# Retimed schedule positions in the attention pipeline: second-layer final projection, load, second projection, and the stack loads of both layers

A Trainium2 kernel in raw Bass, reviewed for correctness before it was run.

## The reference

~~~python
import numpy as np
import jax
import jax.numpy as jnp
def _softmax(x, axis=-1):
    return jax.nn.softmax(x, axis=axis)
def _gelu(x):
    return jax.nn.gelu(x, approximate=True)
def _silu(x):
    return jax.nn.silu(x)
def _sigmoid(x):
    return jax.nn.sigmoid(x)
def _layernorm(x, axis=-1, eps=1e-05):
    m = jnp.mean(x, axis=axis, keepdims=True)
    v = jnp.var(x, axis=axis, keepdims=True)
    return (x - m) / jnp.sqrt(v + eps)
def _scatter_add(tgt, idx, src, axis=0):
    return tgt.at[idx].add(src)
def _segment_sum(src, seg, n):
    return jax.ops.segment_sum(src, seg, n)
kernel_name = 'mk_seq_preln_d2_jaxref_r4_dcb6ec'
def setup_inputs(seed: int=0):
    np.random.seed(seed)
    _w = jnp.asarray
    def _L0_attn_setup():
        import jax, jax.numpy as jnp
        import numpy as np
        B, T, D, H = (4, 512, 256, 16)
        HEAD_DIM = D // H
        LOCAL_WINDOW = 128
        def _rotate_half(t):
            t1, t2 = jnp.split(t, 2, axis=-1)
            return jnp.concatenate([-t2, t1], axis=-1)
        def _apply_rope(q, k):
            Tq, d = (q.shape[2], q.shape[3])
            half = d // 2
            theta = 1.0 / 10000.0 ** (jnp.arange(half, dtype=jnp.float32) / half)
            pos = jnp.arange(Tq, dtype=jnp.float32)
            freqs = pos[:, None] * theta[None, :]
            freqs = jnp.concatenate([freqs, freqs], axis=-1)
            cos = jnp.cos(freqs)[None, None]
            sin = jnp.sin(freqs)[None, None]
            q = q * cos + _rotate_half(q) * sin
            k = k * cos + _rotate_half(k) * sin
            return (q, k)
        key = jax.random.key(seed)
        k1, k2, k3 = jax.random.split(key, 3)
        x = jax.random.normal(k1, (B, T, D), dtype=jnp.float32)
        Wqkv = jax.random.normal(k2, (D, 3 * D), dtype=jnp.float32) * 0.02
        Wout = jax.random.normal(k3, (D, D), dtype=jnp.float32) * 0.02
        return {'x': x, 'Wqkv': Wqkv, 'Wout': Wout}
    _L0_attn_in = _L0_attn_setup()
    def _L0_ffn_setup():
        import jax, jax.numpy as jnp
        import numpy as np
        D, H, N, K = (256, 512, 8, 2)
        B, S = (4, 512)
        key = jax.random.key(seed)
        ks = jax.random.split(key, 4)
        x = jax.random.normal(ks[0], (B, S, D), dtype=jnp.float32)
        Wr = jax.random.normal(ks[1], (N, D), dtype=jnp.float32) / np.sqrt(D)
        br = jnp.zeros((N,), jnp.float32)
        Wl1 = jax.random.normal(ks[2], (N, D, 2 * H), dtype=jnp.float32) / np.sqrt(D)
        bl1 = jnp.zeros((N, 2 * H), jnp.float32)
        Wl2 = jax.random.normal(ks[3], (N, H, D), dtype=jnp.float32) / np.sqrt(H)
        bl2 = jnp.zeros((N, D), jnp.float32)
        biases_N = jnp.zeros((N,), jnp.float32)
        return {'x': x, 'Wr': Wr, 'br': br, 'Wl1': Wl1, 'bl1': bl1, 'Wl2': Wl2, 'bl2': bl2, 'biases_N': biases_N}
    _L0_ffn_in = _L0_ffn_setup()
    def _L1_attn_setup():
        import jax, jax.numpy as jnp
        import numpy as np
        import math
        NUM_HEADS = 16
        DIM = 256
        DH = DIM // NUM_HEADS
        THETA = 10000.0
        SCALE_BASE = 512.0
        def _rotate_half(x):
            x = x.reshape(*x.shape[:-1], -1, 2)
            x1, x2 = (x[..., 0], x[..., 1])
            return jnp.stack((-x2, x1), axis=-1).reshape(*x1.shape[:-1], -1)
        def _xpos_rotate(q, k):
            s = q.shape[2]
            t = jnp.arange(s, dtype=jnp.float32)
            inv_freq = 1.0 / THETA ** (jnp.arange(0, DH, 2, dtype=jnp.float32) / DH)
            freqs = t[:, None] * inv_freq[None, :]
            freqs = jnp.repeat(freqs, 2, axis=-1)
            cos, sin = (jnp.cos(freqs), jnp.sin(freqs))
            base = (jnp.arange(0, DH, 2, dtype=jnp.float32) + 0.4 * DH) / (1.4 * DH)
            power = (t - s // 2) / SCALE_BASE
            scale = base[None, :] ** power[:, None]
            scale = jnp.concatenate((scale, scale), axis=-1)
            q = q * cos * scale + _rotate_half(q) * sin * scale
            inv_scale = 1.0 / scale
            k = k * cos * inv_scale + _rotate_half(k) * sin * inv_scale
            return (q, k)
        key = jax.random.key(seed)
        ks = jax.random.split(key, 5)
        b, s = (2, 512)
        w_scale = DIM ** (-0.5)
        return {'x': jax.random.normal(ks[0], (b, s, DIM), jnp.float32), 'Wq': jax.random.normal(ks[1], (DIM, DIM), jnp.float32) * w_scale, 'bq': jnp.zeros((DIM,), jnp.float32), 'Wk': jax.random.normal(ks[2], (DIM, DIM), jnp.float32) * w_scale, 'bk': jnp.zeros((DIM,), jnp.float32), 'Wv': jax.random.normal(ks[3], (DIM, DIM), jnp.float32) * w_scale, 'bv': jnp.zeros((DIM,), jnp.float32), 'Wo': jax.random.normal(ks[4], (DIM, DIM), jnp.float32) * w_scale, 'bo': jnp.zeros((DIM,), jnp.float32)}
    _L1_attn_in = _L1_attn_setup()
    def _L1_ffn_setup():
        import jax, jax.numpy as jnp
        import numpy as np
        EPS = 1e-05
        @jax.custom_vjp
        def ste_quantize(w):
            scale = jnp.maximum(jnp.mean(jnp.abs(w)), EPS)
            return jnp.clip(jnp.round(w / scale), -1.0, 1.0)
        def _ste_fwd(w):
            return (ste_quantize(w), None)
        def _ste_bwd(_, g):
            return (g,)
        ste_quantize.defvjp(_ste_fwd, _ste_bwd)
        key = jax.random.key(seed)
        k1, k2 = jax.random.split(key)
        x = jax.random.normal(k1, (8, 2048, 256), dtype=jnp.float32)
        weight = jax.random.normal(k2, (256, 256), dtype=jnp.float32) * 0.02
        return {'x': x, 'weight': weight}
    _L1_ffn_in = _L1_ffn_setup()
    _d = {'L0_attn_x': _L0_attn_in['x'], 'L0_attn_Wqkv': _L0_attn_in['Wqkv'], 'L0_attn_Wout': _L0_attn_in['Wout'], 'L0_ffn_Wr': _L0_ffn_in['Wr'], 'L0_ffn_br': _L0_ffn_in['br'], 'L0_ffn_Wl1': _L0_ffn_in['Wl1'], 'L0_ffn_bl1': _L0_ffn_in['bl1'], 'L0_ffn_Wl2': _L0_ffn_in['Wl2'], 'L0_ffn_bl2': _L0_ffn_in['bl2'], 'L0_ffn_biases_N': _L0_ffn_in['biases_N'], 'L1_attn_Wq': _L1_attn_in['Wq'], 'L1_attn_bq': _L1_attn_in['bq'], 'L1_attn_Wk': _L1_attn_in['Wk'], 'L1_attn_bk': _L1_attn_in['bk'], 'L1_attn_Wv': _L1_attn_in['Wv'], 'L1_attn_bv': _L1_attn_in['bv'], 'L1_attn_Wo': _L1_attn_in['Wo'], 'L1_attn_bo': _L1_attn_in['bo'], 'L1_ffn_weight': _L1_ffn_in['weight']}
    _x0 = _d['L0_attn_x']
    _d['L0_attn_x'] = jax.random.normal(jax.random.fold_in(jax.random.key(seed), 1), (16, 512, 256), dtype=_x0.dtype)
    del _x0
    return _d
def reference(L0_attn_x, L0_attn_Wqkv, L0_attn_Wout, L0_ffn_Wr, L0_ffn_br, L0_ffn_Wl1, L0_ffn_bl1, L0_ffn_Wl2, L0_ffn_bl2, L0_ffn_biases_N, L1_attn_Wq, L1_attn_bq, L1_attn_Wk, L1_attn_bk, L1_attn_Wv, L1_attn_bv, L1_attn_Wo, L1_attn_bo, L1_ffn_weight):
    def _L0_attn_ref(x, Wqkv, Wout):
        import jax, jax.numpy as jnp
        import numpy as np
        B, T, D, H = (4, 512, 256, 16)
        HEAD_DIM = D // H
        LOCAL_WINDOW = 128
        def _rotate_half(t):
            t1, t2 = jnp.split(t, 2, axis=-1)
            return jnp.concatenate([-t2, t1], axis=-1)
        def _apply_rope(q, k):
            Tq, d = (q.shape[2], q.shape[3])
            half = d // 2
            theta = 1.0 / 10000.0 ** (jnp.arange(half, dtype=jnp.float32) / half)
            pos = jnp.arange(Tq, dtype=jnp.float32)
            freqs = pos[:, None] * theta[None, :]
            freqs = jnp.concatenate([freqs, freqs], axis=-1)
            cos = jnp.cos(freqs)[None, None]
            sin = jnp.sin(freqs)[None, None]
            q = q * cos + _rotate_half(q) * sin
            k = k * cos + _rotate_half(k) * sin
            return (q, k)
        Bx, Tx, C = x.shape
        h, d, w = (H, HEAD_DIM, LOCAL_WINDOW)
        qkv = x @ Wqkv
        q, k, v = jnp.split(qkv, 3, axis=-1)
        q = q.reshape(Bx, Tx, h, d).transpose(0, 2, 1, 3)
        k = k.reshape(Bx, Tx, h, d).transpose(0, 2, 1, 3)
        v = v.reshape(Bx, Tx, h, d).transpose(0, 2, 1, 3)
        q, k = _apply_rope(q, k)
        idx = jnp.arange(Tx)
        dist = idx[None, :] - idx[:, None]
        allowed = (dist <= 0) & (dist >= -(w - 1))
        scores = jnp.einsum('bhqd,bhkd->bhqk', q, k) / jnp.sqrt(jnp.float32(d))
        scores = jnp.where(allowed[None, None], scores, -jnp.inf)
        weights = jax.nn.softmax(scores, axis=-1)
        out = jnp.einsum('bhqk,bhkd->bhqd', weights, v)
        out = out.transpose(0, 2, 1, 3).reshape(Bx, Tx, C)
        return out @ Wout
    def _L0_ffn_ref(x, Wr, br, Wl1, bl1, Wl2, bl2, biases_N):
        import jax, jax.numpy as jnp
        import numpy as np
        D, H, N, K = (256, 512, 8, 2)
        B, S = (4, 512)
        Bb, Ss, Dd = x.shape
        scores_BSN = jnp.einsum('bsd,nd->bsn', x, Wr) + br
        w_BSN = jax.nn.softmax(scores_BSN, axis=-1)
        _, idx_BSK = jax.lax.top_k(scores_BSN + biases_N[None, None, :], K)
        val_BSK = jnp.take_along_axis(w_BSN, idx_BSK, axis=-1)
        val_BSK = val_BSK / jnp.sum(val_BSK, axis=-1, keepdims=True)
        M = Bb * Ss
        x_MD = x.reshape(M, Dd)
        idx_MK = idx_BSK.reshape(M, K)
        val_MK = val_BSK.reshape(M, K)
        h_NM2H = jnp.einsum('md,ndh->nmh', x_MD, Wl1) + bl1[:, None, :]
        a_NMH, b_NMH = (h_NM2H[..., :H], h_NM2H[..., H:])
        y_NMD = jnp.einsum('nmh,nhd->nmd', jax.nn.silu(a_NMH) * b_NMH, Wl2) + bl2[:, None, :]
        ew_MN = jnp.zeros((M, N), x.dtype)
        ew_MN = ew_MN.at[jnp.arange(M)[:, None], idx_MK].set(val_MK)
        y_MD = jnp.einsum('mn,nmd->md', ew_MN, y_NMD)
        return y_MD.reshape(Bb, Ss, Dd)
    def _L1_attn_ref(x, Wq, bq, Wk, bk, Wv, bv, Wo, bo):
        import jax, jax.numpy as jnp
        import numpy as np
        import math
        NUM_HEADS = 16
        DIM = 256
        DH = DIM // NUM_HEADS
        THETA = 10000.0
        SCALE_BASE = 512.0
        def _rotate_half(x):
            x = x.reshape(*x.shape[:-1], -1, 2)
            x1, x2 = (x[..., 0], x[..., 1])
            return jnp.stack((-x2, x1), axis=-1).reshape(*x1.shape[:-1], -1)
        def _xpos_rotate(q, k):
            s = q.shape[2]
            t = jnp.arange(s, dtype=jnp.float32)
            inv_freq = 1.0 / THETA ** (jnp.arange(0, DH, 2, dtype=jnp.float32) / DH)
            freqs = t[:, None] * inv_freq[None, :]
            freqs = jnp.repeat(freqs, 2, axis=-1)
            cos, sin = (jnp.cos(freqs), jnp.sin(freqs))
            base = (jnp.arange(0, DH, 2, dtype=jnp.float32) + 0.4 * DH) / (1.4 * DH)
            power = (t - s // 2) / SCALE_BASE
            scale = base[None, :] ** power[:, None]
            scale = jnp.concatenate((scale, scale), axis=-1)
            q = q * cos * scale + _rotate_half(q) * sin * scale
            inv_scale = 1.0 / scale
            k = k * cos * inv_scale + _rotate_half(k) * sin * inv_scale
            return (q, k)
        b, s, _ = x.shape
        def split_heads(t):
            return t.reshape(b, s, NUM_HEADS, DH).transpose(0, 2, 1, 3)
        q_mat = split_heads(x @ Wq.T + bq)
        k_mat = split_heads(x @ Wv.T + bv)
        v_mat = split_heads(x @ Wk.T + bk)
        q_mat, k_mat = _xpos_rotate(q_mat, k_mat)
        scores = jnp.einsum('bhqd,bhkd->bhqk', q_mat, k_mat) / math.sqrt(DH * NUM_HEADS)
        causal = jnp.tril(jnp.ones((s, s), dtype=bool))
        scores = jnp.where(causal[None, None], scores, -jnp.inf)
        weights = jax.nn.softmax(scores, axis=-1)
        inter = jnp.einsum('bhqk,bhkd->bhqd', weights, v_mat)
        inter = inter.transpose(0, 2, 1, 3).reshape(b, s, DIM)
        return inter @ Wo.T + bo
    def _L1_ffn_ref(x, weight):
        import jax, jax.numpy as jnp
        import numpy as np
        EPS = 1e-05
        @jax.custom_vjp
        def ste_quantize(w):
            scale = jnp.maximum(jnp.mean(jnp.abs(w)), EPS)
            return jnp.clip(jnp.round(w / scale), -1.0, 1.0)
        def _ste_fwd(w):
            return (ste_quantize(w), None)
        def _ste_bwd(_, g):
            return (g,)
        ste_quantize.defvjp(_ste_fwd, _ste_bwd)
        w_ternary = ste_quantize(weight)
        scale = jnp.maximum(jnp.mean(jnp.abs(weight)), EPS)
        return jnp.einsum('bsi,oi->bso', x, w_ternary * scale)
    x = L0_attn_x
    x = x + _L0_attn_ref(_layernorm(x, axis=-1), L0_attn_Wqkv, L0_attn_Wout)
    x = x + _L0_ffn_ref(_layernorm(x, axis=-1), L0_ffn_Wr, L0_ffn_br, L0_ffn_Wl1, L0_ffn_bl1, L0_ffn_Wl2, L0_ffn_bl2, L0_ffn_biases_N)
    x = x + _L1_attn_ref(_layernorm(x, axis=-1), L1_attn_Wq, L1_attn_bq, L1_attn_Wk, L1_attn_bk, L1_attn_Wv, L1_attn_bv, L1_attn_Wo, L1_attn_bo)
    x = x + _L1_ffn_ref(_layernorm(x, axis=-1), L1_ffn_weight)
    return x
_drawn_inputs = setup_inputs
def setup_inputs(seed=0):
    import zlib
    import numpy as np
    out = dict(_drawn_inputs(seed))
    spreads = {'L0_ffn_br': (0.0, 0.1),
     'L0_ffn_bl1': (0.0, 0.1),
     'L0_ffn_bl2': (0.0, 0.1),
     'L0_ffn_biases_N': (0.0, 0.1),
     'L1_attn_bq': (0.0, 2.0),
     'L1_attn_bk': (0.0, 0.1),
     'L1_attn_bv': (0.0, 2.0),
     'L1_attn_bo': (0.0, 0.1)}
    factors = {}
    for name, (base, spread) in spreads.items():
        noise = np.random.default_rng([zlib.crc32(name.encode()), seed]).standard_normal(out[name].shape)
        drawn = base * np.exp(spread * noise) if base else spread * noise
        out[name] = jnp.asarray(drawn.astype(out[name].dtype))
    for name, factor in factors.items():
        out[name] = (out[name] * factor).astype(out[name].dtype)
    return out
~~~

## The kernel before

This version passed the check below.

Parts that the change does not touch are left out, as marked.

~~~python
import numpy as np
import concourse.bass as bass
from concourse import mybir
from contextlib import ExitStack
F32 = mybir.dt.float32
F32R = mybir.dt.float32r
BF16 = mybir.dt.bfloat16
I32 = mybir.dt.int32
ALU = mybir.AluOpType
ACT = mybir.ActivationFunctionType
AX = mybir.AxisListType
B, T, D = 16, 512, 256
P = 128
NT = T // P
KC = D // P
H, DH = 16, 16
HG = 4
NG = H // HG
NE, FF = 8, 512
EPS = 1e-5
WINDOW = 128
MASKED = -1e30
STORED = (((0, 3), (0, 2), (0, 1)), ((0, 1), (0, 1), (0, 1), (1, 1), (1, 1), (2, 1)))
STORED_AT = ((0, 3, 5), (0, 1, 2, 3, 4, 5))
NR = 6
VW = DH + 1
RING = 4
ROWS = NR * DH
AUG = ROWS + 2
class Seq:
    def __init__(self, pair, c):
        self.pair, self.c = pair, c
    def __add__(self, n):
        return Seq(self.pair, self.c + n)
    @property
    def slot(self):
        return self.c % 2
    def index(self):
        return self.c if self.pair is None else self.pair * 2 + self.c
    def count(self, per_seq, n=0):
        rest = self.c * per_seq + n
        return max(rest, 0) if self.pair is None else self.pair * (2 * per_seq) + rest
    def slot_count(self, per_use):
        rest = (self.c // 2 + 1) * per_use
        return max(rest, 0) if self.pair is None else self.pair * per_use + rest
def fresh(engine):
    engine.get_value_cache().nocache = True
def bank_steps(first, width):
    out = []
    for b in range(NT):
        w = width(b)
        per = 512 // w
        out += [(b, h, per, first(b), w) for h in range(0, HG, per)]
    return out
def merged(lists):
    out = []
    for items in lists:
        out += items
    return [step for _, _, step in sorted((pos, n, step) for n, (pos, step) in enumerate(out))]
def counted(order, kinds):
    return {st: n for n, st in enumerate(st for st in order if st[0] in kinds)}
held = {}
def attention(nc, name, *args):
    held["attention"] = (name,) + args
def pipeline(nc, name, x_in, x_out, w_all, w_out, tables, biases, window, scale, consts, routed, mixed, ternary_w):
    ident_d, identb_d, masks_d = consts
    if window:
        s_steps = bank_steps(lambda b: max(0, b - 1) * P, lambda b: min(2, b + 1) * P)
        t_steps = bank_steps(lambda b: b * P, lambda b: min(2, NT - b) * P)
    else:
        s_steps = bank_steps(lambda b: 0, lambda b: (b + 1) * P)
        t_steps = bank_steps(lambda b: b * P, lambda b: (NT - b) * P)
    NSG = len(s_steps)
    NS = NSG * NG
    p_width = [w for b, h, per, q0, w in t_steps if h == 0]
    NTAB = tables.shape[0]
    parts_d = nc.dram_tensor(f"{name}_parts_dram", [2, 2, NR, 2, P, T], BF16, kind="Internal").ap()
    def main_steps(i):
        units = [(g, b) for g in range(NG) for b in range(NT)]
        t_of = {b: [k for k, st in enumerate(t_steps) if st[0] == b] for b in range(NT)}
        def scores(u):
            return [(t_steps[k][2] * t_steps[k][4] + 256, ("T", i, u[0], k)) for k in t_of[u[1]]]
        timed = scores(units[0])
        for n, u in enumerate(units):
            nxt = scores(units[n + 1]) if n + 1 < len(units) else []
            timed += nxt[:1] + [(4 * p_width[u[1]], ("PV", i) + u)] + nxt[1:]
        total, at, out = sum(c for c, _ in timed), 0, []
        for c, st in timed:
            out.append(((at + c / 2) / total, st))
            at += c
        return out
    def turn(i):
        s, m, o = i + 1, i + 2, i - 1
        out = []
        if 0 <= i < B:
            out += [(0.05, ("minus", i, 1, 0)), (0.19, ("minus", i, 1, 1))]
            main = main_steps(i)
            out += main
            done = {st[2]: pos for pos, st in main if st[0] == "PV" and st[3] == NT - 1}
            for g in range(NG):
                out.append((done[g] + 0.001, ("sums", i, g)))
                if g < NG - 1:
                    out += [(done[g] + 0.035, ("flip", i, g)), (done[g] + 0.055, ("scale", i, g))]
        if 0 <= o < B:
            out += [(0.02, ("flip", o, NG - 1)), (0.04, ("scale", o, NG - 1)), (0.08, ("back", o, 0)),
                    (0.105, ("back", o, 1)), (0.13, ("out", o, 0)), (0.15, ("out", o, 1)), (0.155, ("add", o, 0)),
                    (0.175, ("add", o, 1))]
            out += [(0.185 + 0.015 * t, ("stats2", o, t)) for t in range(NT)] + [(0.235, ("aggr2", o))]
            if routed:
                out += [(0.28 + 0.02 * t, ("norm2", o, t)) for t in range(NT)]
                out += [(0.18, ("y", o)), (0.54, ("turn2", o, 0)), (0.56, ("turn2", o, 1)), (0.64, ("score", o)),
                        (0.736, ("exp2", o)), (0.842, ("place", o))]
                out += [(0.70 + 0.0142 * k, ("gates", o, k)) for k in range(20)]
            else:
                out += [(0.255 + 0.015 * t, ("norm2", o, t)) for t in range(NT)]
                out += [(0.33, ("turn2", o, 0)), (0.345, ("turn2", o, 1)), (0.39, ("last", o, 0)), (0.405, ("last", o, 1)),
                        (0.42, ("final", o, 0)), (0.435, ("final", o, 1)), (0.44, ("y", o))]
        if routed and 0 <= i - 2 < B:
            out += [(0.20 + 0.055 * k, ("scatter", i - 2, k)) for k in range(2 * NT)]
        if routed:
            for j, at in ((2 * i, 0.14), (2 * i + 1, 0.40)):
                if 0 <= j < NE * NW // WCOLS:
                    out += [(at, ("fetch", j)), (at + 0.16, ("high", j)), (at + 0.17, ("rest", j)), (at + 0.20, ("keep", j))]
            if i == B:
                out.append((0.03, ("pads",)))
        if 0 <= s < B:
            lo, hi = 0.03, 0.97
            out += [(lo + (hi - lo) * (k + 0.5) / NS, ("S", s, k // NSG, k % NSG)) for k in range(NS)]
            out += [(0.01, ("v", s)), (0.035, ("vcopy", s, 0)), (0.055, ("vcopy", s, 1)), (0.575 if mixed else 0.505, ("minus", s, 0, 0)), (0.68, ("minus", s, 0, 1))]
        for n, back in ((m, 1), (m + 1, 0)):
            if not 0 <= n < B or n == m and m and not mixed:
                continue
            if mixed:
                steps = [(0.455, ("load", n)), (1.07, ("aggr", n))]
                for t in range(NT):
                    steps += [(0.60 + 0.02 * t, ("gather", n, 0, t)), (0.76 + 0.03 * t, ("mix", n, 0, t)),
                              (0.78 + 0.03 * t, ("gather", n, 1, t)), (0.91 + 0.025 * t, ("mix", n, 1, t)),
                              (1.0 + 0.015 * t, ("stats", n, t))]
            else:
                steps = [(0.55, ("load", n)), (0.88, ("aggr", n))] + [(0.80 + 0.02 * t, ("stats", n, t)) for t in range(NT)]
            out += [(at - back, st) for at, st in steps if n == 0 and back or n and int(at) == back]
        if biases and 0 <= m < B:
            out.append((0.70, ("shift", m)))
        if biases and m == 0:
            out.append((0.22, ("bias",)))
        if mixed and s == 0:
            out.append((0.0, ("quantise",)))
        if 0 <= m < B:
            out += [(0.12 + 0.015 * t if mixed else 0.125 + 0.015 * t, ("norm", m, t)) for t in range(NT)]
            out += [(0.205, ("turn", m, 0)), (0.22, ("turn", m, 1))]
            for a in range(2):
                p = 0.265 + 0.18 * a if mixed else 0.27 + 0.13 * a
                out += [(p, ("project", m, a)), (p + 0.04, ("rope", m, a, 0)), (p + 0.065, ("rope", m, a, 1)),
                        (p + 0.15, ("part", m, a, 0)), (p + 0.21, ("part", m, a, 1)), (p + 0.27, ("store", m, a))]
            out += [(0.72 + 0.04 * g, ("stack", m, g)) for g in range(NG - 1)] + [(1.0, ("stack", m, NG - 1))]
        return out
    order = []
    for i in range(-2, B + 2):
        order += merged([turn(i)])
    bank_use = counted([st for st in order if not (st[0] in ("turn", "out", "turn2", "last") and st[2])],
                       ("v", "turn", "project", "out", "turn2", "score", "last"))
    flip_use = counted([st for st in order if st[0] != "minus" or st[3]], ("flip", "back", "minus"))
    exps_before = {st: sum(other[0] == "T" for other in order[:n]) for n, st in enumerate(order) if st[0] == "scatter"}
    ctx = ExitStack()
    with ctx:
        def sb(n, shape, dt=F32):
            return ctx.enter_context(nc.sbuf_tensor(f"{name}_{n}", shape, dt))
        semaphores = []
        def give_back():
            nc.clear_and_free_semaphores(semaphores)
            nc.all_engine_barrier()
        ctx.callback(give_back)
        def sem(n):
            semaphores.append(nc.alloc_semaphore(name=f"{name}_{n}"))
            return semaphores[-1]
        bank = [ctx.enter_context(nc.psum_tensor(f"{name}_bank{i}", [P, 512], F32)) for i in range(8)]
        WB, SB_, TB_, PVB, TRB = bank[0:2], bank[2:4], bank[4:6], bank[6], bank[7]
        wh = sb("wh", [P, KC, 3 * D], F32R)
        wl = sb("wl", [P, KC, 3 * D], F32R)
        wo = sb("wo", [P, KC, D])
        tab = sb("tab", [P, NTAB, T])
        ident = sb("ident", [P, P])
        identb = sb("identb", [P, P], BF16)
        mask = sb("mask", [P, 2, 512], BF16)
        smask = sb("smask", [P, 512], BF16)
        junk = sb("junk", [P, 2, 512], BF16)
        if biases:
            bqk = sb("bqk", [P, 4])
            boa = sb("boa", [P, D])
        power = sb("power", [P, NT])
        xt = [sb(f"xt{i}", [P, NT, D]) for i in range(RING)]
        xn = sb("xn", [P, NT, D])
        stats, stats2 = (sb(f"stats{i}", [P, NT, 6]) for i in range(2))
        mv, mv2 = (sb(f"mv{i}", [P, NT, 2]) for i in range(2))
        ve, ve2 = (sb(f"ve{i}", [P, NT]) for i in range(2))
        rstd, rstd2 = (sb(f"rstd{i}", [P, NT]) for i in range(2))
        lean, lean2 = (sb(f"lean{i}", [P, NT]) for i in range(2))
        shift, shift2 = (sb(f"shift{i}", [P, NT]) for i in range(2))
        xh = sb("xh", [P, KC, T], F32R)
        xl = sb("xl", [P, KC, T], F32R)
        rt = sb("rt", [P, 4, T])
        qk = sb("qk", [P, 2, 2, T])
        parts = sb("parts", [P, 2, 3, 2, T], BF16)
        qst = [sb(f"qst{i}", [AUG, H, T], BF16) for i in range(2)]
        kst = [sb(f"kst{i}", [AUG, H, T], BF16) for i in range(2)]
        va = [sb(f"va{i}", [P, NT, H * VW + 32 - VW]) for i in range(2)]
        nmax = sb("nmax", [P, NT, H])
        nparts = [sb(f"nparts{i}", [P, NT, 2, H // 2], BF16) for i in range(2)]
        nmt = [sb(f"nmt{i}", [H, T], BF16) for i in range(2)]
        pr = [sb(f"pr{b}", [P, HG, p_width[b]]) for b in range(NT)]
        ou = sb("ou", [P, T])
        rec = [sb(f"rec{i}", [P, NT, HG]) for i in range(2)]
        on = sb("on", [P, NT, D])
        ot = sb("ot", [P, KC, T])
        bvc = ot[:, 0, 0:KC * P].rearrange("p (c n) -> p c n", c=KC)
        bob = ot[:, 1, 0:D]
        all_ones = ot[:, 1, D:D + P]
        if routed:
            xs, wr_d, br_d, bn_d, below_d, before_d, choice, ws_d, w1_d, w2_d, starts_d, kept = routed
            gate, place, expert, taken = choice
            rn, row, tile_tab, per_expert, yrow, scattered, padded = kept
            ws = sb("ws", [P, 2, WCOLS])
            starts = sb("starts", [P, NE + NE * NE + TILES + NJ])
            base = sb("base", [P, 2, B * NT])
            below = sb("below", [P, NE, NE])
            before = sb("before", [P, P], BF16)
            ones = sb("ones", [P, P], BF16)
            numbers = sb("numbers", [P, NE])
            wr = sb("wr", [P, KC, NE])
            brb = sb("brb", [P, NE])
            bnb = sb("bnb", [P, NE])
            sc = sb("sc", [P, NT, NE])
            bs = sb("bs", [P, NT, NE])
            ex = sb("ex", [P, NT, NE])
            gt = sb("gt", [P, NT, NE, NE])
            ge = sb("ge", [P, NT, NE, NE])
            rank = sb("rank", [P, NT, NE])
            red = sb("red", [P, 4, NT])
            hot = sb("hot", [P, 2, NT, NE])
            picked = sb("picked", [P, 3, 2, NT, NE])
            weight = sb("weight", [P, 2, NT])
            spot = sb("spot", [P, 2, NT])
            who = sb("who", [P, 2, NT])
            chosen = sb("chosen", [P, NT, NE], BF16)
            pos = sb("pos", [P, NT, NE])
        if mixed:
            ys, gate_d, yrow_d = mixed
            gate = sb("gate", [P, 2, B * NT])
            yrow = sb("yrow", [P, 2, B * NT], I32)
            yg = sb("yg", [P, NT, D])
            tern = sb("tern", [P, KC, D])
            factor = sb("factor", [P, 1])
        const_loaded, ident_loaded, index_loaded, w_loaded, ones_loaded = (
            sem(n) for n in ("const_loaded", "ident_loaded", "index_loaded", "w_loaded", "ones_loaded"))
        wh_done, wl_done, fills, ones_done, set_done, bias_step, tern_step = (
            sem(n) for n in ("wh_done", "wl_done", "fills", "ones_done", "set_done", "bias_step", "tern_step"))
        w_raw = rt[:, :, :].rearrange("p n t -> p (n t)")[:, 0:KC * 3 * D].rearrange("p (c n) -> p c n", c=KC)
        loads = [(tab[:, :, :], tables.rearrange("n p t -> p n t")),
                 (identb[:, :], identb_d), (mask[:, :, :], masks_d[:, 2:4, :]),
                 (smask[:, T - 2 * P if window else T - P:T], masks_d[:, 0 if window else 1, 0:2 * P if window else P])]
        by_group = w_out.rearrange("(j p) g n -> j p g n", j=HG)
        for g in range(NG):
            loads.append((wo[g % 2 * HG * DH:(g % 2 + 1) * HG * DH, g // 2, :], by_group[:, 0:DH, g, :]))
        if routed:
            loads += [(below[:, :, :], below_d.partition_broadcast(P)), (before[:, :], before_d),
                      (wr[:, :, :], wr_d), (brb[:, :], br_d.partition_broadcast(P)),
                      (bnb[:, :], bn_d.partition_broadcast(P)), (starts[:, :], starts_d.partition_broadcast(P))]
        if mixed:
            tw, tq = on[:, 0:KC, :], on[:, KC:2 * KC, :]
            inverse, rowsum = (mv2[:, :, :].rearrange("p t n -> p (t n)")[:, n:n + 1] for n in range(2))
            loads.append((tw, ternary_w.rearrange("(c p) n -> p c n", p=P)))
        if biases:
            bq2, bv2, bo2 = biases
            loads += [(bqk[:, :], bq2), (bob, bo2.partition_broadcast(P))]
            loads += [(bvc[:, c, 0:1], bv2[c * P:(c + 1) * P].unsqueeze(1)) for c in range(KC)]
        x_loaded = [sem(f"x_loaded{i}") for i in range(RING)]
        parts_stored = [sem(f"parts_stored{i}") for i in range(2)]
        stack_loaded = [[sem(f"stack_loaded{i}{g}") for g in range(NG)] for i in range(2)]
        nmax_loaded = [[sem(f"nmax_loaded{i}{half}") for half in range(2)] for i in range(2)]
        y_stored = [sem(f"y_stored{i}") for i in range(RING)]
        stats_done, stats2_done = sem("stats_done"), sem("stats2_done")
        var_done, var2_done = sem("var_done"), sem("var2_done")
        ve_done, ve2_done = sem("ve_done"), sem("ve2_done")
        rstd_done, rstd2_done = sem("rstd_done"), sem("rstd2_done")
        shift_done, shift2_done = sem("shift_done"), sem("shift2_done")
        xn_done, xn2_done = sem("xn_done"), sem("xn2_done")
        shifted = sem("shifted")
        exped = sem("exped")
        chosen_done = sem("chosen_done")
        gates_step = sem("gates_step")
        rows_done = sem("rows_done")
        counted_rows = sem("counted_rows")
        ws_loaded, high_done, rest_done, ws_stored = (sem(n) for n in ("ws_loaded", "high_done", "rest_done", "ws_stored"))
        plan_step = sem("plan_step")
        gathered = [sem(f"gathered{t}") for t in range(NT)]
        mixed_in = sem("mixed_in")
        bank_full = [sem(f"bank_full{n}") for n in range(2)]
        bank_free = [sem(f"bank_free{n}") for n in range(2)]
        xh_done = sem("xh_done")
        xl_done = sem("xl_done")
        qk_rotated = sem("qk_rotated")
        part0_done = sem("part0_done")
        rest1_done = sem("rest1_done")
        part1_done = sem("part1_done")
        part2_done = sem("part2_done")
        s_done = sem("s_done")
        max_done = sem("max_done")
        nhigh_done = sem("nhigh_done")
        nparts_done = sem("nparts_done")
        t_done = sem("t_done")
        exp_done = sem("exp_done")
        pv_done = sem("pv_done")
        pv_copied = sem("pv_copied")
        flip_full = sem("flip_full")
        flip_free = sem("flip_free")
        rec_done = sem("rec_done")
        res_done = sem("res_done")
        block = ctx.enter_context(nc.Block())
        @block.sync
        def _(sp):
            if mixed:
                sp.dma_start(yrow[:, :, :], yrow_d).then_inc(index_loaded, 16)
                sp.dma_start(gate[:, :, :], gate_d).then_inc(index_loaded, 16)
            sp.dma_start(xt[0][:, :, :], x_in[0].rearrange("(t p) d -> p t d", p=P)).then_inc(x_loaded[0], 16)
            sp.dma_start(w_raw, w_all).then_inc(w_loaded, 16)
            sp.dma_start(ident[:, :], ident_d).then_inc(ident_loaded, 16)
            for dst, src in loads:
                sp.dma_start(dst, src).then_inc(const_loaded, 16)
            sp.wait_ge(ones_done, 1)
            for i in range(2):
                sp.dma_start(kst[i][ROWS:AUG, :, :], junk[0:2 * H, 0, :]).then_inc(ones_loaded, 16)
            for st in order:
                if st[0] == "fetch":
                    j = st[1]
                    e, c = divmod(j, NW // WCOLS)
                    src = w1_d[e][:, c, :] if c < KC else w2_d[e].rearrange("p c n -> p (c n)")
                    sp.wait_ge(ws_stored, 16 * j)
                    sp.dma_start(ws[:, 1, :], src).then_inc(ws_loaded, 16)
                elif st[0] == "keep":
                    j = st[1]
                    e, c = divmod(j, NW // WCOLS)
                    sp.wait_ge(rest_done, j + 1)
                    sp.dma_start(ws_d[e][:, :, c * WCOLS:(c + 1) * WCOLS], ws[:, :, :]).then_inc(ws_stored, 16)
                elif st[0] == "pads":
                    sp.wait_ge(counted_rows, 1)
                    zeros = ws[:, 0, 0:D].unsqueeze(1).broadcast_to([P, 2 * NT, D])
                    for e in range(NE):
                        n = sp.value_load(per_expert[0:1, e:e + 1], min_val=0, max_val=(B - 1) * T)
                        sp.dma_start(xs[bass.ds(n + e * REGION, 2 * TILE), :].rearrange("(t p) d -> p t d", p=P), zeros)\
                            .then_inc(padded, 16)
                elif st[0] == "load" and st[1]:
                    m = st[1]
                    if m >= RING:
                        sp.wait_ge(y_stored[m % RING], 16 * (m // RING))
                        sp.wait_ge(xn2_done, NT * (m - RING + 1))
                    sp.dma_start(xt[m % RING][:, :, :], x_in[m].rearrange("(t p) d -> p t d", p=P))\
                        .then_inc(x_loaded[m % RING], 16)
                elif st[0] == "store":
                    m, a = st[1:]
                    sp.wait_ge(part2_done, 2 * m + a + 1)
                    for r, (p0, np_) in enumerate(STORED[a]):
                        src = parts[:, a, p0:p0 + np_]
                        dst = parts_d[m % 2, a, STORED_AT[a][r]:STORED_AT[a][r] + np_]
                        sp.dma_start(dst.rearrange("r b p n -> p (r b) n"), src.rearrange("p r b n -> p (r b) n"))\
                            .then_inc(parts_stored[a], 16)
                elif st[0] == "stack":
                    m, g = st[1:]
                    if g == 0:
# ... lines 369 to 391 left out
        def _(pool):
# ... lines 393 to 400 left out
            for st in order:
                if st[0] == "rest":
                    j = st[1]
                    pool.wait_ge(high_done, j + 1)
                    nc.gpsimd.tensor_tensor(ws[:, 1, :].bitcast(F32R), ws[:, 1, :], ws[:, 0, :], ALU.subtract)\
                        .then_inc(rest_done, 1)
                elif st[0] == "aggr":
                    m = st[1]
                    pool.wait_ge(var_done, m + 1)
# ... lines 410 to 427 left out
                elif st[0] == "scatter":
# ... lines 429 to 432 left out
                    if r + 3 < B:
                        pool.wait_ge(stack_loaded[(r + 3) % 2][NG - 1], 32 * ((r + 3) // 2 + 1))
                    pool.wait_ge(exp_done, exps_before[st])
                    pool.indirect_dma_start(
# ... lines 437 to 474 left out
        def _(act):
            act.wait_ge(w_loaded, 16)
            nc.scalar.copy(wh[:, :, :], w_raw).then_inc(wh_done, 1)
            for st in order:
# ... lines 479 to 482 left out
                elif st[0] == "norm":
                    m, t = st[1:]
                    if t == 0:
                        act.wait_ge(shift_done, m + 1)
                        if m:
                            act.wait_ge(bank_full[1], bank_use["turn", m - 1, 0] + 1)
                        if mixed and m >= 4:
                            act.wait_ge(bank_full[1], bank_use["turn2", m - 4, 0] + 1)
                    nc.scalar.activation(xn[:, t, :], xt[m % RING][:, t, :], ACT.Identity,
                                         bias=shift[:, t:t + 1], scale=rstd[:, t:t + 1]).then_inc(xn_done, 1)
                elif st[0] == "norm2":
                    o, t = st[1:]
                    if t == 0:
                        act.wait_ge(shift2_done, o + 1)
                        if o:
                            act.wait_ge(bank_full[1], bank_use["turn2", o - 1, 0] + 1)
                        if routed:
                            act.wait_ge(scattered[o % 2], 16 * 2 * NT * (o // 2))
# ... lines 501 to 503 left out
                    nc.scalar.activation(dst[:, t, :], xt[o % RING][:, t, :], ACT.Identity,
                                         bias=shift2[:, t:t + 1], scale=rstd2[:, t:t + 1]).then_inc(xn2_done, 1)
                elif st[0] == "turn2":
                    o, c = st[1:]
                    act.wait_ge(bank_full[c], bank_use["turn2", o, 0] + 1)
                    act.wait_ge(bank_full[1], bank_use["out", o, 0] + 1)
                    nc.scalar.copy(ot[:, c, :], WB[c][:, :]).then_inc(bank_free[c], 1)
# ... lines 511 to 530 left out
                elif st[0] == "vcopy":
# ... lines 532 to 534 left out
                    if n == 0:
                        act.wait_ge(pv_done, max(0, s - 1) * NG * NT)
                    act.wait_ge(bank_full[n], bank_use["v", s] + 1)
                    nc.scalar.copy(va[s % 2][:, 2 * n:2 * n + 2, 0:H * VW]
# ... lines 539 to 546 left out
                elif st[0] == "T":
# ... lines 548 to 551 left out
                    if h == 0:
                        act.wait_ge(pv_done, max(0, i * NG * NT + (g - 1) * NT + b + 1))
                    nc.scalar.activation(pr[b][:, h:h + per, :],
                                         TB_[at % 2][:, 0:per * w].rearrange("p (h w) -> p h w", h=per),
                                         ACT.Exp, scale=scale).then_inc(exp_done, 1)
                elif st[0] == "sums":
                    i, g = st[1:]
                    at = i * NG + g
                    act.wait_ge(pv_done, i * NG * NT + (g + 1) * NT)
                    if at >= 1:
                        act.wait_ge(flip_full, flip_use["flip", (at - 1) // NG, (at - 1) % NG] + 1)
                    nc.scalar.copy(ou[:, :], PVB[:, :]).then_inc(pv_copied, 1)
                elif st[0] == "back":
# ... lines 565 to 571 left out
        def _(dve):
            GATES = 18
# ... lines 574 to 589 left out
            for st in order:
# ... lines 591 to 616 left out
                elif st[0] == "stats":
                    m, t = st[1:]
                    if t == 0:
                        dve.wait_ge(x_loaded[m % RING], 16 * (m // RING + 1))
                    if mixed:
                        dve.wait_ge(mixed_in, NT * (2 * m + 1) + t + 1)
                    nc.vector.bn_stats(stats[:, t, :], xt[m % RING][:, t, :]).then_inc(stats_done, 1)
                elif st[0] == "aggr":
                    m = st[1]
                    dve.wait_ge(stats_done, NT * (m + 1))
# ... lines 627 to 647 left out
                elif st[0] == "aggr2":
# ... lines 649 to 653 left out
                    last.then_inc(var2_done, 1)
                elif st[0] == "final":
                    o, n = st[1:]
                    dve.wait_ge(bank_full[n], bank_use["last", o, 0] + 1)
# ... lines 658 to 816 left out
                elif st[0] == "scale":
                    i, g = st[1:]
                    at = i * NG + g
                    by_head = TRB[:, :].rearrange("p (t j r) -> p t j r", t=NT, j=HG)
                    dve.wait_ge(flip_full, flip_use["flip", i, g] + 1)
# ... lines 822 to 892 left out
        def _(pe):
# ... lines 894 to 903 left out
            for st in order:
# ... lines 905 to 913 left out
                elif st[0] == "turn":
# ... lines 915 to 920 left out
                    last.then_inc(bank_full[c], 1)
                elif st[0] == "turn2":
                    o, c = st[1:]
                    pe.wait_ge(xn2_done, NT * (o + 1))
                    pe.wait_ge(bank_free[c], bank_use["turn2", o, 0])
                    src = rn[o % 2] if routed else xn
                    for t in range(NT):
# ... lines 928 to 949 left out
                elif st[0] == "last":
# ... lines 951 to 954 left out
                    if n == 0:
                        pe.wait_ge(bank_free[1], bank_use["turn2", o, 0] + 1)
                    for t in range(2 * n, 2 * n + 2):
                        for c in range(KC):
# ... lines 959 to 1030 left out
                elif st[0] == "PV":
                    i, g, b = st[1:]
                    if b == 0:
                        pe.wait_ge(pv_copied, i * NG + g)
                    if (g, b) == (0, 0):
                        for n in range(2):
# ... lines 1037 to 1044 left out
                elif st[0] == "flip":
                    i, g = st[1:]
                    pe.wait_ge(pv_copied, i * NG + g + 1)
                    pe.wait_ge(flip_free, flip_use[st])
                    for t in range(NT):
# ... lines 1050 to 1067 left out
TILE = T
REGION = B * T + TILE
TILES = (2 * B * T + NE * (TILE - 1)) // TILE
FC = FF // P
NJ = B * T // TILE
NW = KC * 2 * FF + FC * D
WCOLS = 2 * FF
# ... lines 1075 to 1086 left out
def experts(nc, xs, ys, w1_d, b1_d, w2_d, b2_d, starts_d, ident_d, choice, yrow):
    gate, place, expert, taken = choice
    gate_d = nc.dram_tensor("gate_dram", [P, 2, B * NT], F32, kind="Internal").ap()
    yrow_d = nc.dram_tensor("yrow_dram", [P, 2, B * NT], I32, kind="Internal").ap()
    ws_d = nc.dram_tensor("ws_dram", [NE, P, 2, NW], F32, kind="Internal").ap()
    held["choice"] = (gate_d, yrow_d)
    ctx = ExitStack()
    with ctx:
        def sb(n, shape, dt=F32):
            return ctx.enter_context(nc.sbuf_tensor(f"e_{n}", shape, dt))
        def sem(n):
            return ctx.enter_context(nc.semaphore(f"e_{n}"))
# ... lines 1099 to 1106 left out
        bank = [ctx.enter_context(nc.psum_tensor(f"e_bank{i}", [P, 512], F32)) for i in range(8)]
        AB, BB, YB, TB = bank[0:2], bank[2:4], bank[4:6], bank[6:8]
# ... lines 1109 to 1142 left out
        with nc.Block() as block:
            @block.sync
            def _(sp):
# ... lines 1146 to 1167 left out
                def step(s, m):
                    fresh(sp)
                    if m and s:
                        after = m + 1
                        final = isinstance(after.index(), int) and after.index() == TILES
                        e = expert_of(m)
                        r = None if final else row_of(after)
                        weights_of(m, e, None if final else lambda: rows_of(after, r))
                    elif m:
                        e, r0, r1 = expert_of(m), row_of(m), row_of(m + 1)
# ... lines 1178 to 1303 left out
def combine(nc, x_in, x_out, ys, gate, yrow):
    held["mixed"] = (x_in, ys)
def ternary(nc, x_in, x_out, w_d, ident_d):
    name, _, _, w_all, w_out, tables, biases, window, scale, consts = held["attention"]
    x1, ys = held["mixed"]
    pipeline(nc, name, x1, x_out, w_all, w_out, tables, biases, window, scale, consts, None,
             (ys,) + held["choice"], w_d)
def rotary_tables():
    theta = (1.0 / 10000.0 ** (np.arange(DH // 2, dtype=np.float32) / np.float32(DH // 2))).astype(np.float32)
    f = np.arange(T, dtype=np.float32)[:, None] * theta[None, :]
    return np.stack([np.repeat(g(f).T, H, axis=0) for g in (np.cos, np.sin)]).astype(np.float32)
def xpos_tables():
    inv = (1.0 / 10000.0 ** (np.arange(0, DH, 2, dtype=np.float32) / np.float32(DH))).astype(np.float32)
# ... lines 1317 to 1323 left out
    for s in (full, (np.float32(1.0) / full).astype(np.float32)):
        for odd in range(2):
            for g in (np.cos, np.sin):
                out.append(np.repeat((g(f) * s[:, odd::2]).T, H, axis=0))
    return np.stack(out).astype(np.float32)
def masks():
    r, c = np.arange(P)[:, None], np.arange(P)[None, :]
    lower = np.where(c <= r, 0.0, MASKED)
    before = np.where(c > r, 0.0, MASKED)
    return np.stack([np.tile(m, (1, 512 // m.shape[1])) for m in (
# ... lines 1334 to 1337 left out
def kernel(**inputs):
# ... lines 1339 to 1344 left out
    def padded_out(w):
        out = np.zeros((NG, HG, 32, D), np.float32)
        out[:, :, :DH] = w.reshape(NG, HG, DH, D)
        return np.ascontiguousarray(out.reshape(NG, P, D).transpose(1, 0, 2))
    wqkv = a["L0_attn_Wqkv"]
    w0 = np.concatenate([wqkv[:, :D][:, by_halves], wqkv[:, D:2 * D][:, by_halves], wqkv[:, 2 * D:]], 1)
    w1 = np.concatenate([a["L1_attn_Wq"].T[:, by_parity], a["L1_attn_Wv"].T[:, by_parity], a["L1_attn_Wk"].T], 1)
    bqk = np.stack([a["L1_attn_bq"][by_parity][:P], a["L1_attn_bq"][by_parity][P:],
                    a["L1_attn_bv"][by_parity][:P], a["L1_attn_bv"][by_parity][P:]], 1)
    arrays = {
# ... lines 1355 to 1359 left out
        "wr": chunked(a["L0_ffn_Wr"].T), "br": a["L0_ffn_br"], "bn": a["L0_ffn_biases_N"],
        "we1": np.stack([chunked(w) for w in a["L0_ffn_Wl1"]]),
        "be1": np.ascontiguousarray(a["L0_ffn_bl1"].reshape(NE, 2 * FC, P).transpose(0, 2, 1)),
        "we2": np.ascontiguousarray(a["L0_ffn_Wl2"].reshape(NE, FC, P, D).transpose(0, 2, 1, 3)),
# ... lines 1364 to 1372 left out
    d = {k: nc.dram_tensor(f"in_{k}", v.shape, mybir.dt.from_np(v.dtype), kind="ExternalInput").ap()
         for k, v in arrays.items()}
    out = nc.dram_tensor("out", [B, T, D], F32, kind="ExternalOutput").ap()
    x1, x2, x3 = (nc.dram_tensor(n, [B, T, D], F32, kind="Internal").ap() for n in ("x1", "x2", "x3"))
    consts = (d["ident"], d["identb"], d["masks"])
    attention(nc, "a0", d["x"], x1, d["w0"], d["wo0"], d["tab0"], None, True, DH ** -0.5, consts)
    xs = nc.dram_tensor("xs", [NE * REGION, D], F32, kind="Internal").ap()
    ys = nc.dram_tensor("ys", [TILES * TILE, D], F32, kind="Internal").ap()
    with ExitStack() as ctx:
        gate, place, expert = (ctx.enter_context(nc.sbuf_tensor(n, [P, 2, B * NT], F32))
                               for n in ("gate", "place", "expert"))
        taken = ctx.enter_context(nc.sbuf_tensor("taken", [P, NE], F32))
        yrow = ctx.enter_context(nc.sbuf_tensor("yrow", [P, 2, B * NT], I32))
# ... lines 1386 to 1395 left out
~~~

## The change

The pipeline sorts its steps by a fractional position within each turn, and every engine walks that one order. This version shifts several steps slightly later. In the second layer these are `turn2`, `last`, `final`, `y`, the `load` of a later sequence, and `project` of half 1 with the steps derived from it; in both layers it is the first three `stack` loads. The aim is to have each step's inputs ready when its engine reaches it, so that in-order engines stall less; the arithmetic is unchanged.

~~~diff
--- before.py
+++ after.py
@@ -112,10 +112,10 @@
                         (0.736, ("exp2", o)), (0.842, ("place", o))]
                 out += [(0.70 + 0.0142 * k, ("gates", o, k)) for k in range(20)]
             else:
                 out += [(0.255 + 0.015 * t, ("norm2", o, t)) for t in range(NT)]
-                out += [(0.33, ("turn2", o, 0)), (0.345, ("turn2", o, 1)), (0.39, ("last", o, 0)), (0.405, ("last", o, 1)),
-                        (0.42, ("final", o, 0)), (0.435, ("final", o, 1)), (0.44, ("y", o))]
+                out += [(0.355, ("turn2", o, 0)), (0.37, ("turn2", o, 1)), (0.41, ("last", o, 0)), (0.42, ("last", o, 1)),
+                        (0.435, ("final", o, 0)), (0.445, ("final", o, 1)), (0.45, ("y", o))]
         if routed and 0 <= i - 2 < B:
             out += [(0.20 + 0.055 * k, ("scatter", i - 2, k)) for k in range(2 * NT)]
         if routed:
             for j, at in ((2 * i, 0.14), (2 * i + 1, 0.40)):
@@ -130,9 +130,9 @@
         for n, back in ((m, 1), (m + 1, 0)):
             if not 0 <= n < B or n == m and m and not mixed:
                 continue
             if mixed:
-                steps = [(0.455, ("load", n)), (1.07, ("aggr", n))]
+                steps = [(0.48, ("load", n)), (1.07, ("aggr", n))]
                 for t in range(NT):
                     steps += [(0.60 + 0.02 * t, ("gather", n, 0, t)), (0.76 + 0.03 * t, ("mix", n, 0, t)),
                               (0.78 + 0.03 * t, ("gather", n, 1, t)), (0.91 + 0.025 * t, ("mix", n, 1, t)),
                               (1.0 + 0.015 * t, ("stats", n, t))]
@@ -148,12 +148,12 @@
         if 0 <= m < B:
             out += [(0.12 + 0.015 * t if mixed else 0.125 + 0.015 * t, ("norm", m, t)) for t in range(NT)]
             out += [(0.205, ("turn", m, 0)), (0.22, ("turn", m, 1))]
             for a in range(2):
-                p = 0.265 + 0.18 * a if mixed else 0.27 + 0.13 * a
+                p = 0.265 + 0.19 * a if mixed else 0.27 + 0.13 * a
                 out += [(p, ("project", m, a)), (p + 0.04, ("rope", m, a, 0)), (p + 0.065, ("rope", m, a, 1)),
                         (p + 0.15, ("part", m, a, 0)), (p + 0.21, ("part", m, a, 1)), (p + 0.27, ("store", m, a))]
-            out += [(0.72 + 0.04 * g, ("stack", m, g)) for g in range(NG - 1)] + [(1.0, ("stack", m, NG - 1))]
+            out += [(0.735 + 0.04 * g, ("stack", m, g)) for g in range(NG - 1)] + [(1.0, ("stack", m, NG - 1))]
         return out
     order = []
     for i in range(-2, B + 2):
         order += merged([turn(i)])
~~~

## The check

The check is the build for the chip, then a run in the instruction-level simulator with its race detector on. The run must end, and the outputs must be finite and agree with the reference within bounds. The ways it can end:

A. it passes
B. a data race: two accesses to the same memory (SBUF, PSUM or DRAM) that nothing orders, a PSUM bank conflict among them
C. a semaphore race: a wait that different increments can meet, or an increment or clear that is not ordered with a wait and can change what the wait sees
D. deadlock or hang: instructions wait on each other for ever, whether the build finds the cycle, the simulator stops, or the run times out
E. NaN or inf turns up in an output or on the way
F. wrong values: finite, but they differ from the reference by more than the check allows
G. a read of memory that was never written or still holds another tile's data, or an access out of bounds
H. the build refuses the kernel: no space, an operand or instruction that the hardware rules do not allow, or a check of the builder such as low-precision accumulation
I. the chip stops the program with an error

## The review, before the run

Only positions change. No instruction, operand, address or wait expression is edited. Two things that can break are a count derived from `order`, or a wait whose target now sits later in the order than the waiter.

**Counts from the order.** `bank_use` numbers the uses of `WB`.
- Before, a second-layer turn reads: v 0.01, out 0.13, turn 0.205, project 0 0.265, turn2 0.33, last 0.39, project 1 0.445.
- After, the last three are 0.355, 0.41 and 0.455, so the sequence is the same.
- The uncounted second halves stay within their groups: `turn2` 1 at 0.37 is before `last` 0, and `last` 1 at 0.42 is before project 1.
- `flip_use` covers flip, back and minus, none of which moved.
- `exps_before` counts T steps before a scatter, and neither moved.

**`xt` ring (the tightest place).** In turn i, `load` fetches sequence i+3 into the slot of o = i-1.
- It waits for `y_stored[m % RING]` at `16 * (m // RING)` and for `xn2_done`.
- The chain is `final` 0.435 and 0.445, then `y` 0.45, then `load` 0.48. The store still precedes the load that needs it, including if both are on sync.
- For i = 0 the load is sequence 3, which has no reuse wait. For i = 1 the waited store is that of sequence 0, in the same turn.
- The first consumer of the loaded tile is mix at 0.76.

**`WB`, `ot`, `xn`.**
- `turn2` on PE waits `bank_free[c]` for all earlier uses, so it follows the release after project 0. The second rope step at 0.33 now clearly precedes it.
- ACT copies to `ot`, and `last` waits `bank_free[1], bank_use["turn2", o, 0] + 1`.
- The next writer of `ot` is `back` in the next turn at 0.08.
- `norm2` ends at 0.30, before `turn2`. The next `norm` waits on `bank_full[1], bank_use["turn2", m - 4, 0] + 1`, which names exactly this o.
- Project 1 at 0.455 follows `final` 1 at 0.445, so PE does not wait on a later DVE step.
- PSUM ownership still passes by these semaphores, so no bank is shared in time.

**`qk`, `parts`, DRAM parts.**
- Half 1 moves as a block: rope 0.495 and 0.52, part 0.605 and 0.665, store 0.725.
- Half 0's parts end at 0.475, still before rope of half 1, even if scratch is shared.
- Store 1 at 0.725 precedes stack 0 at 0.735, as 0.715 preceded 0.72.
- `parts_d[m % 2]` is reused only after project m, which follows S of sequence m-2 on PE, and S waits for the stack loads.

**`qst`/`kst`, both layers.** The stack shift is not guarded by `mixed`, so the routed layer changes too.
- Its stores are at 0.54 and 0.67, before 0.735.
- Stacks overwrite the slot of sequence i, whose group 2 finishes near 0.76 in both layers, with its T steps earlier. Stack 2 at 0.815 is later than before, so it gains slack.
- Stack 3 stays at 1.0, and the scatter wait on `stack_loaded[...][NG - 1]` refers to that unmoved step of an earlier turn.

**Pairs that do swap.**
- `last` 1 now follows part (m,0,0) at 0.415.
- `load` follows part (m,0,1) at 0.475.
- The gathers at 0.60 and 0.66 precede parts of half 1 at 0.605 and 0.665.
- Stack 1 follows mix at 0.76, and stack 2 follows the gather at 0.81.
- Moved PE, ACT and DVE steps also cross some S and T steps.

None of these pairs shares a buffer or semaphore in the visible lines, and sync's own sequence of `load`, `store` and `stack` is unchanged.

**Semaphores.** DMA counts per step are untouched, and no second DMA joins a semaphore earlier than before.

**Numerics, shapes, capacity.** These are identical to the version that passed.

**Least trust.** The gather/part swap deserves it, because the waits of both are in omitted lines. A gather that leaned on a wait made by a preceding part step on the same engine would lose it. Gathers write `yg`, whose readers are the mixes, and part steps touch neither, so this is unlikely.

Chances: A 93%, B 2%, C 1%, D 2%, E 0.3%, F 0.6%, G 0.5%, H 0.4%, I 0.2%.

Forecast: A.

## The result

The version passed the check. It also gave the right result on a Trainium2 chip.

## An earlier try

An earlier version of this change deadlocked:

~~~text
DeadlockException: Deadlock detected!
simulate(): machine quiescent with 47 timeline(s) still parked — deadlock:
  core 0 I-17621: parked on SemWait { wait: SyncWait { sync_type: semaphore, id: 189, ant_name: Some("a1_bank_free1"), wait_mode: sem_ge_imm, wait_value: Some(17), wait_reg: None }, receive_overhead_ns: 0 }
  core 0 I-18328: parked on SemWait { wait: SyncWait { sync_type: semaphore, id: 195, ant_name: Some("a1_part1_done"), wait_mode: sem_ge_imm, wait_value: Some(7), wait_reg: None }, receive_overhead_ns: 35 }
  core 0 I-18330: parked on DeviceAcquire { device: Engine { engine: Pool, component: WAIT_STAGE }, role: OTHER, parts: DeviceParts { mask: 65535, mode: 0 } }
  core 0 I-19445: parked on SemWait { wait: SyncWait { sync_type: semaphore, id: 201, ant_name: Some("a1_t_done"), wait_mode: sem_ge_imm, wait_value: Some(65), wait_reg: None }, receive_overhead_ns: 8 }
  core 0 I-19447: parked on DeviceAcquire { device: Engine { engine: Activation, component: WAIT_STAGE }, role: OTHER, parts: DeviceParts { mask: 65535, mode: 0 } }
[cut]
~~~

From that version to this one:

~~~diff
--- before.py
+++ after.py
@@ -107,20 +107,20 @@
                     (0.175, ("add", o, 1))]
             out += [(0.185 + 0.015 * t, ("stats2", o, t)) for t in range(NT)] + [(0.235, ("aggr2", o))]
             if routed:
                 out += [(0.28 + 0.02 * t, ("norm2", o, t)) for t in range(NT)]
                 out += [(0.18, ("y", o)), (0.54, ("turn2", o, 0)), (0.56, ("turn2", o, 1)), (0.64, ("score", o)),
                         (0.736, ("exp2", o)), (0.842, ("place", o))]
                 out += [(0.70 + 0.0142 * k, ("gates", o, k)) for k in range(20)]
             else:
                 out += [(0.255 + 0.015 * t, ("norm2", o, t)) for t in range(NT)]
-                out += [(0.355, ("turn2", o, 0)), (0.37, ("turn2", o, 1)), (0.415, ("last", o, 0)), (0.43, ("last", o, 1)),
-                        (0.445, ("final", o, 0)), (0.46, ("final", o, 1)), (0.465, ("y", o))]
+                out += [(0.355, ("turn2", o, 0)), (0.37, ("turn2", o, 1)), (0.41, ("last", o, 0)), (0.42, ("last", o, 1)),
+                        (0.435, ("final", o, 0)), (0.445, ("final", o, 1)), (0.45, ("y", o))]
         if routed and 0 <= i - 2 < B:
             out += [(0.20 + 0.055 * k, ("scatter", i - 2, k)) for k in range(2 * NT)]
         if routed:
             for j, at in ((2 * i, 0.14), (2 * i + 1, 0.40)):
                 if 0 <= j < NE * NW // WCOLS:
                     out += [(at, ("fetch", j)), (at + 0.16, ("high", j)), (at + 0.17, ("rest", j)), (at + 0.20, ("keep", j))]
             if i == B:
                 out.append((0.03, ("pads",)))
         if 0 <= s < B:
@@ -143,22 +143,22 @@
             out.append((0.70, ("shift", m)))
         if biases and m == 0:
             out.append((0.22, ("bias",)))
         if mixed and s == 0:
             out.append((0.0, ("quantise",)))
         if 0 <= m < B:
             out += [(0.12 + 0.015 * t if mixed else 0.125 + 0.015 * t, ("norm", m, t)) for t in range(NT)]
             out += [(0.205, ("turn", m, 0)), (0.22, ("turn", m, 1))]
             for a in range(2):
-                p = 0.265 + 0.18 * a if mixed else 0.27 + 0.13 * a
+                p = 0.265 + 0.19 * a if mixed else 0.27 + 0.13 * a
                 out += [(p, ("project", m, a)), (p + 0.04, ("rope", m, a, 0)), (p + 0.065, ("rope", m, a, 1)),
                         (p + 0.15, ("part", m, a, 0)), (p + 0.21, ("part", m, a, 1)), (p + 0.27, ("store", m, a))]
-            out += [(0.72 + 0.04 * g, ("stack", m, g)) for g in range(NG - 1)] + [(1.0, ("stack", m, NG - 1))]
+            out += [(0.735 + 0.04 * g, ("stack", m, g)) for g in range(NG - 1)] + [(1.0, ("stack", m, NG - 1))]
         return out
     order = []
     for i in range(-2, B + 2):
         order += merged([turn(i)])
     bank_use = counted([st for st in order if not (st[0] in ("turn", "out", "turn2", "last") and st[2])],
                        ("v", "turn", "project", "out", "turn2", "score", "last"))
     flip_use = counted([st for st in order if st[0] != "minus" or st[3]], ("flip", "back", "minus"))
     exps_before = {st: sum(other[0] == "T" for other in order[:n]) for n, st in enumerate(order) if st[0] == "scatter"}
     ctx = ExitStack()
~~~

## Which parts matter

Each of these was run through the same check:

- the change without its part at lines 116 to 117 (from `out += [(0.33, ("turn2", o, 0)), (0.345, ("turn2", o, 1)), (0.39, ("la`) of the kernel before: passed the check
- the change without its part at lines 134 to 134 (from `steps = [(0.455, ("load", n)), (1.07, ("aggr", n))]`) of the kernel before: passed the check
- the change without its part at lines 152 to 155 (from `p = 0.265 + 0.18 * a if mixed else 0.27 + 0.13 * a`) of the kernel before: passed the check

## Why

The change edits only sort positions. Each engine has its own instruction stream and meets the others only at semaphores (the Trainium skill, "Trainium Architecture — The Big Picture"). A moved position can therefore close a cycle without any shared buffer being misused. The earlier try shows the place where it did.

**`final` against `project` half 1, second layer.** This is the riskiest place.

- Order of `WB` uses: turn -2 has turn and two projects (0 to 2). Turns -1 and 0 each have v, turn and two projects (3 to 10). Turn 1 has v 11, out 12, turn 13, project 14, turn2 15, last 16, project (3,1) 17.
- The parked wait `a1_bank_free1`, value 17, has the value that project (3,1) waits for on PE by the form printed for `turn2`: `pe.wait_ge(bank_free[c], bank_use["turn2", o, 0])`; the printed line I-17621 itself is that of `y` of sequence 0 on sync, which needs the same release. Project's own wait line is left out.
- The missing release is that of `last` half 1, which `final` half 1 drains on DVE.

Code order in the earlier try: project 1 on PE at 0.445, then an S step, then `final` 1 on DVE at 0.46. The causal layer has 11 S groups per head group, so `NS` is 44, and k = 19 sits at 0.03 + 0.94·19.5/44 = 0.4466.

PE stood at project 1, waiting for the release by `final` 1. DVE could not reach `final` 1 if it first had to take the maximum of the S step that PE would issue after project 1. That closes the cycle. That DVE takes that maximum is inferred from `s_done` and `max_done`; DVE's parked line is cut.

`a1_t_done`, value 65, fits: 44 T steps of sequence 0 plus 21. The awaited step is T(1, 1, 9), at 0.4485 by the costs in `main_steps`, which PE also issues after project 1. ACT is then a victim. The Pool wait on `a1_part1_done` is only consistent with a stopped producer.

This version puts `final` 1 at 0.445 and project 1 at 0.455, with S k = 19 between them. PE issues that S step before it waits at project 1, and DVE finishes `final` 1 before it needs the S step.

**The runs with a part left out.** Without the project and stack part, `final` 1 and project 1 are nominally both at 0.445. No S, T or PV step lies between them, so PE has nothing to owe DVE there, and the run passed. Without the `turn2`/`last`/`final` part, `final` 1 is back at 0.435 and project 1 at 0.455; this passed too. So project's new position is not needed for the pass, and neither is the later `final`.

**`store` against `stack`.** Both are on sync. In the second layer store (m,1) is at 0.265 + 0.19 + 0.27 = 0.725, before stack 0 at 0.735. Moving project without stack would put stack 0 at 0.72 ahead of the store, and sync would hang if stack 0 waits on `parts_stored`. That wait is left out above; not run, because the part was removed whole.

**`load` against `y`.** `sp.wait_ge(y_stored[m % RING], 16 * (m // RING))` waits for the store of the sequence one turn behind, at 0.45; `load` is at 0.48. With `load` back at 0.455 the order still holds, and that run passed. `load` at 0.455 with `y` at 0.465, as the earlier try placed `y`, would invert it; not run.

**Not settled.** No run separates the earlier try's two repairs fully. By position, project 1 at 0.455 with `final` 1 at 0.46 has no S or T step between and might also pass; not run. Nothing shown says whether the new schedule is faster.

## On a chip

The version also gave the right result on a Trainium2 chip, so correctness is not left open for the inputs run. Whether engines stall less there is open: no timing is shown.

## The review in hindsight

The forecast was right. The deciding step was "Project 1 at 0.455 follows `final` 1 at 0.445, so PE does not wait on a later DVE step." That is the pair that deadlocked in the earlier try, and the opening risk, "a wait whose target now sits later in the order than the waiter", is the right mechanism.

There is a real flaw in how the crossings were closed: "Moved PE, ACT and DVE steps also cross some S and T steps. None of these pairs shares a buffer or semaphore in the visible lines". A cycle over in-order engines needs no shared buffer between the crossing steps. In the earlier try the S step at 0.4466 most likely closed the loop merely by lying between project 1 and `final` 1. Computing the S positions from `lo + (hi - lo) * (k + 0.5) / NS` would have shown that an S step falls inside the margin of 0.010.

"Least trust" went to the gather/part swap, while the thin margin was the `final`/project pair. The chance for D, 2%, was low for a change whose main risk is order.

## What to carry to other kernels

When only the positions in a static schedule change, list each wait whose release comes from another in-order engine, and check that the release precedes the wait in the order. Where it does not, look at every step between the two: one that the waiting engine must issue, and the releasing engine must consume first, directly or through another engine, closes a cycle. Work out the positions of evenly spread steps in numbers, since here a gap of 0.015 was enough to hold one. Move chained steps together, as was done here with `store` and `stack`.
